# Software-pipeline depth of the code, transpose and product stages in the graph-attention layer kernel

A Trainium2 kernel in raw Bass, reviewed for correctness before it was run.

## The reference

~~~python
import numpy as np
import jax
import jax.numpy as jnp
def _softmax(x, axis=-1):
    return jax.nn.softmax(x, axis=axis)
def _gelu(x):
    return jax.nn.gelu(x, approximate=True)
def _silu(x):
    return jax.nn.silu(x)
def _sigmoid(x):
    return jax.nn.sigmoid(x)
def _layernorm(x, axis=-1, eps=1e-05):
    m = jnp.mean(x, axis=axis, keepdims=True)
    v = jnp.var(x, axis=axis, keepdims=True)
    return (x - m) / jnp.sqrt(v + eps)
def _scatter_add(tgt, idx, src, axis=0):
    return tgt.at[idx].add(src)
def _segment_sum(src, seg, n):
    return jax.ops.segment_sum(src, seg, n)
kernel_name = 'mk_adj_preln_d1_adj_r2_d8f14c'
def setup_inputs(seed: int=0):
    np.random.seed(seed)
    _w = jnp.asarray
    def _rec_inputs():
        import jax
        import jax.numpy as jnp
        _gk = jax.random.key(seed)
        x = -0.0005207 + 1.001 * jax.random.normal(jax.random.fold_in(_gk, 1), (4096, 128), jnp.float32)
        _a = jax.random.bernoulli(jax.random.fold_in(_gk, 2), 0.000488281, (4096, 4096))
        _a = jnp.logical_or(_a, jnp.swapaxes(_a, -1, -2))
        _a = jnp.logical_or(_a, jnp.eye(4096, dtype=bool))
        adj = _a.astype(jnp.int32)
        return (x, adj)
    x, adj = _rec_inputs()
    def _L0_gnn_setup():
        import jax, jax.numpy as jnp
        import numpy as np
        N = 4096
        D_IN = 128
        D_OUT = 128
        NEG_INF = -9000000000000000.0
        key = jax.random.key(seed)
        k1, k2, k3, k4 = jax.random.split(key, 4)
        node_features = jax.random.normal(k1, (N, D_IN), dtype=jnp.float32)
        adjacency_matrix = jax.random.randint(k2, (N, N), 0, 2, dtype=jnp.int32)
        W = jax.random.normal(k3, (D_OUT, D_IN), dtype=jnp.float32) / np.sqrt(D_IN)
        b_W = jnp.zeros((D_OUT,), dtype=jnp.float32)
        a_vec = jax.random.normal(k4, (2 * D_OUT,), dtype=jnp.float32) / np.sqrt(2 * D_OUT)
        b_a = jnp.zeros((1,), dtype=jnp.float32)
        return {'node_features': node_features, 'adjacency_matrix': adjacency_matrix, 'W': W, 'b_W': b_W, 'a_vec': a_vec, 'b_a': b_a}
    _L0_gnn_all = _L0_gnn_setup()
    _L0_gnn_in = {k: v for k, v in _L0_gnn_all.items() if k in ('W', 'b_W', 'a_vec', 'b_a')}
    del _L0_gnn_all
    return {'x': x, 'adj': adj, 'L0_gnn_W': _L0_gnn_in['W'], 'L0_gnn_b_W': _L0_gnn_in['b_W'], 'L0_gnn_a_vec': _L0_gnn_in['a_vec'], 'L0_gnn_b_a': _L0_gnn_in['b_a']}
def reference(x, adj, L0_gnn_W, L0_gnn_b_W, L0_gnn_a_vec, L0_gnn_b_a):
    import jax
    import jax.numpy as jnp
    def _L0_gnn_ref(node_features, adjacency_matrix, W, b_W, a_vec, b_a):
        import jax, jax.numpy as jnp
        import numpy as np
        N = 4096
        D_IN = 128
        D_OUT = 128
        NEG_INF = -9000000000000000.0
        h = node_features @ W.T + b_W
        a1, a2 = (a_vec[:D_OUT], a_vec[D_OUT:])
        e = (h @ a1)[:, None] + (h @ a2)[None, :] + b_a[0]
        e = jnp.where(e > 0, e, 0.2 * e)
        scores = jnp.where(adjacency_matrix > 0, e, jnp.float32(NEG_INF))
        attention = jax.nn.softmax(scores, axis=1)
        h_prime = attention @ h
        return h_prime
    h = jnp.maximum(_layernorm(x, axis=-1), 0.0)
    x = x + _L0_gnn_ref(h, adj, L0_gnn_W, L0_gnn_b_W, L0_gnn_a_vec, L0_gnn_b_a)
    return x
_drawn_inputs = setup_inputs
def setup_inputs(seed=0):
    import zlib
    import numpy as np
    out = dict(_drawn_inputs(seed))
    spreads = {'L0_gnn_b_W': (0.0, 0.1)}
    factors = {}
    for name, (base, spread) in spreads.items():
        noise = np.random.default_rng([zlib.crc32(name.encode()), seed]).standard_normal(out[name].shape)
        drawn = base * np.exp(spread * noise) if base else spread * noise
        out[name] = jnp.asarray(drawn.astype(out[name].dtype))
    for name, factor in factors.items():
        out[name] = (out[name] * factor).astype(out[name].dtype)
    return out
~~~

## The kernel before

This version passed the check below.

~~~python
import math
from contextlib import ExitStack
import concourse.bass as bass
from concourse import mybir
P = 128
ALU = mybir.AluOpType
ACT = mybir.ActivationFunctionType
F32 = mybir.dt.float32
I32 = mybir.dt.int32
BF16 = mybir.dt.bfloat16
F16 = mybir.dt.float16
AX_X = mybir.AxisListType.X
AX_XY = mybir.AxisListType.XY
RMAX = bass.bass_isa.ReduceOp.max
LN_EPS = 1e-5
SLOPE = 0.2
NEG_INF = -9e15
LOW_SCALE = 2048.0
SHIFT = 11 * math.log(2.0)
SHIFT_MAX = 2.75
SPREAD_MAX = 12.0
def gat_layer_kernel(nc, x, adj, W, b_W, a_vec, b_a, out):
    N, DIN = x.shape
    DOUT = W.shape[0]
    assert DIN == P and DOUT == P and N % P == 0
    NT = N // P
    NF = DOUT + 1
    BT = 8
    BC = BT * P
    NB = N // BC
    QC = N // 2
    PER = 2
    NIT = NT // PER
    LEAD = 2
    AHEAD = 3
    CT = 4
    NCH = NT // CT
    STEPS = 8
    with ExitStack() as ctx:
        def sb(name, shape, dt):
            return ctx.enter_context(nc.sbuf_tensor(name, shape, dt))
        def sem(name):
            return ctx.enter_context(nc.semaphore(name))
        adj_sb = sb("adj_sb", [P, 2 * PER, QC], I32)
        sgn = sb("sgn", [P, PER, N], BF16)
        code = sb("code", [P, PER, N], BF16)
        t_row = sb("t_row", [P, N], F32)
        ct = sb("ct", [P, 4, BC], F16)
        dt_ = sb("dt_", [P, 4, BC], F16)
        U = sb("U", [P, NT, 2 * NF], F16)
        V = sb("V", [P, NT, 2 * NF], F16)
        H = sb("H", [P, NT, NF], F32)
        x_sb = sb("x_sb", [P, NT, DIN], F32)
        Z = sb("Z", [P, NT, NF], F32)
        hT = sb("hT", [P, CT * P * 2], F32)
        fin = sb("fin", [P, PER, 2, 2 * NF], F32)
        mix = sb("mix", [P, PER, 3, DOUT], F32)
        Wn = sb("Wn", [P, DIN], F32)
        WT = sb("WT", [P, DOUT + 2], F32)
        a_sb = sb("a_sb", [P, 2], F32)
        b_col = sb("b_col", [P, 1], F32)
        b_row = sb("b_row", [P, DOUT], F32)
        ba_row = sb("ba_row", [P, 1], F32)
        ident = sb("ident", [P, P], F32)
        identb = sb("identb", [P, P], BF16)
        ones = sb("ones", [P, P], F32)
        wa2 = sb("wa2", [P, P], F32)
        bbc = sb("bbc", [P, P], F32)
        stats = sb("stats", [P, NT, 6], F32)
        mv = sb("mv", [P, NT, 2], F32)
        rstd = sb("rstd", [P, 2, NT], F32)
        cc = sb("cc", [P, 2], F32)
        scol = sb("scol", [P, NT], F32)
        negs = sb("negs", [P, NT], F32)
        tcol = sb("tcol", [P, NT], F32)
        zz = sb("zz", [P, 4, NT], F32)
        ab = sb("ab", [P, 2, NT], F32)
        ew = sb("ew", [P, 4, NT], F32)
        tmx = sb("tmx", [P, 2, NCH], F32)
        tt = sb("tt", [P, 10], F32)
        gg = sb("gg", [P, 8], F32)
        den = sb("den", [P, NT], F32)
        rg = sb("rg", [P, NT], F32)
        low_unit = sb("low_unit", [P, DOUT], F32)
        rden = sb("rden", [P, NT], F32)
        bad = sb("bad", [P, NT + 4], F32)
        flag = sb("flag", [P, 1], I32)
        c_half = sb("c_half", [P, 1], F32)
        c_one = sb("c_one", [P, 1], F32)
        c_eps = sb("c_eps", [P, 1], F32)
        uf = sb("uf", [P, 2, CT, NF], F32)
        wsq = uf[:, 0, 0, 0:DIN]
        vf = sb("vf", [P, 2, CT, NF], F32)
        vd = sb("vd", [P, 2, CT, NF], F32)
        tx = sb("tx", [P, 3], F32)
        warm = sb("warm", [P, 1], F32)
        ps_t = ctx.enter_context(nc.psum_tensor("ps_t", [P, 4, 512], F32))
        ps_a = ctx.enter_context(nc.psum_tensor("ps_a", [P, 4, 512], F32))
        def tbank(i):
            return ps_t[:, i, :].bitcast(BF16)
        s_adj = [sem(f"s_adj{i}") for i in range(2 * PER)]
        s_x = [sem(f"s_x{i}") for i in range(NCH // 2)]
        s_w = sem("s_w")
        s_cst = sem("s_cst")
        s_bbc = sem("s_bbc")
        s_wsq = sem("s_wsq")
        s_wT = sem("s_wT")
        s_wTs = sem("s_wTs")
        s_wa = sem("s_wa")
        s_was = sem("s_was")
        s_dve = sem("s_dve")
        s_act = sem("s_act")
        s_pl = sem("s_pl")
        s_g = sem("s_g")
        s_var = sem("s_var")
        s_std = sem("s_std")
        s_xn = sem("s_xn")
        s_xT = sem("s_xT")
        s_hT = sem("s_hT")
        s_h = sem("s_h")
        s_hs = sem("s_hs")
        s_tr = sem("s_tr")
        s_z = sem("s_z")
        s_ew = sem("s_ew")
        u_low = sem("u_low")
        v_scaled = sem("v_scaled")
        v_high = sem("v_high")
        v_left = sem("v_left")
        v_low = sem("v_low")
        s_b = sem("s_b")
        s_R = sem("s_R")
        s_s = sem("s_s")
        s_gate = sem("s_gate")
        s_st = sem("s_st")
        s_hd = sem("s_hd")
        s_tp = sem("s_tp")
        s_neg = sem("s_neg")
        s_ab = sem("s_ab")
        s_idb = sem("s_idb")
        s_xb = sem("s_xb")
        sgn_ready = sem("sgn_ready")
        code_ready = sem("code_ready")
        tp_ready = sem("tp_ready")
        d_ready = sem("d_ready")
        c_ready = sem("c_ready")
        mm_done = sem("mm_done")
        fin_a = sem("fin_a")
        fin_b = sem("fin_b")
        s_den = sem("s_den")
        s_rden = sem("s_rden")
        s_rg = sem("s_rg")
        p_low = sem("p_low")
        p_sum = sem("p_sum")
        p_att = sem("p_att")
        res_ready = sem("res_ready")
        s_out = sem("s_out")
        s_bad = sem("s_bad")
        s_flag = sem("s_flag")
        g_adj = sem("g_adj")
        g_dve = sem("g_dve")
        g_sc = sem("g_sc")
        g_exp = sem("g_exp")
        g_tp = sem("g_tp")
        g_ev = sem("g_ev")
        g_mm = sem("g_mm")
        g_res = sem("g_res")
        g_out = sem("g_out")
        adj_t = adj.rearrange("(g p) n -> p g n", p=P)
        x_t = x.rearrange("(g p) d -> p g d", p=P)
        out_t = out.rearrange("(g p) d -> p g d", p=P)
        def chained(eng, s):
            count = [0]
            def step(ins):
                count[0] += 1
                ins.then_inc(s, 1)
                eng.wait_ge(s, count[0])
            return step
        with nc.Block() as block:
            def rounds(eng, body, first=1):
                for it in range(first):
                    body(it)
                with eng.Fori(first, NIT - 1) as it:
                    body(it)
                body(NIT - 1)
            def past(eng, s, it, per, value):
                if isinstance(it, int):
                    if per * it + value > 0:
                        eng.wait_ge(s, per * it + value)
                else:
                    eng.wait_ge(s, it * per + value)
            def last_round(it):
                return isinstance(it, int) and it == NIT - 1
            def hooked(step, before):
                def body(it):
                    for n in range(PER * NB):
                        if isinstance(it, int) and it == 0 and n in before:
                            before[n]()
                        step(it, n)
                return body
            def finish_step(k, stage):
                return NB * (k + 1) + LEAD + stage
            def finishes(it, n, stages, finish):
                for k in range(PER):
                    for stage in stages:
                        back, at = divmod(finish_step(k, stage), PER * NB)
                        if at == n and not (isinstance(it, int) and it < back):
                            finish(it - back, k, stage)
            def finishes_after(stages, finish):
                for k in range(PER):
                    for stage in stages:
                        if finish_step(k, stage) >= PER * NB:
                            finish(NIT - 1, k, stage)
            @block.sync
            def _(sp):
                def load_x(c):
                    r = slice(2 * c * CT, 2 * (c + 1) * CT)
                    sp.dma_start(x_sb[:, r, :], x_t[:, r, :]).then_inc(s_x[c], 16)
                load_x(0)
                sp.dma_start(Wn[:], W).then_inc(s_w, 16)
                for k in range(2):
                    sp.dma_start(a_sb[:, k:k + 1], a_vec[k * P:(k + 1) * P].rearrange("(p a) -> p a", a=1)
                                 ).then_inc(s_w, 16)
                sp.dma_start(b_col[:], b_W.rearrange("(p a) -> p a", a=1)).then_inc(s_w, 16)
                for c in range(1, NCH // 2):
                    load_x(c)
                sp.dma_start(ba_row[:], b_a.rearrange("(a n) -> a n", a=1).to_broadcast([P, 1])).then_inc(s_b, 16)
                sp.dma_start(b_row[:], b_W.rearrange("(a n) -> a n", a=1).to_broadcast([P, DOUT])).then_inc(s_b, 16)
                for h in range(2 * PER):
                    sp.dma_start(adj_sb[:, h, :],
                                 adj_t[:, h // 2, (h % 2) * QC:(h % 2 + 1) * QC]).then_inc(s_adj[h], 16)
                def load(it):
                    tile = [sp.snap(it * PER + k) if not isinstance(it, int) else it * PER + k for k in range(PER)]
                    for h in range(2 * PER):
                        past(sp, sgn_ready, it, 2 * PER, h + 1 - 2 * PER)
                        sp.dma_start(adj_sb[:, h:h + 1, :],
                                     adj_t[:, bass.ds(tile[h // 2], 1), (h % 2) * QC:(h % 2 + 1) * QC]
                                     ).then_inc(s_adj[h], 16)
                def store(it):
                    first = it * PER if isinstance(it, int) else sp.snap(it * PER)
                    past(sp, res_ready, it, PER, PER)
                    sp.dma_start(out_t[:, bass.ds(first, PER), :],
                                 Z[:, bass.ds(first, PER), 0:DOUT]).then_inc(s_out, 16)
                load(1)
                with sp.Fori(2, NIT) as it:
                    load(it)
                    store(it - 2)
                store(NIT - 2)
                store(NIT - 1)
                sp.wait_ge(s_out, 16 * NIT)
            @block.scalar
            def _(act):
                def signs(it, h):
                    past(act, s_adj[h], it, 16, 16)
                    past(act, code_ready, it, PER * NB, 2 * h + 2 - PER * NB)
                    nc.scalar.activation(sgn[:, h // 2, (h % 2) * QC:(h % 2 + 1) * QC], adj_sb[:, h, :], ACT.Sign,
                                         bias=c_half[:, 0:1]).then_inc(sgn_ready, 1)
                def c_part(it, n):
                    past(act, d_ready, it, PER * NB, n + 1)
                    past(act, mm_done, it, PER * NB, n + 1 - 4)
                    nc.scalar.activation(ct[:, n % 4, :], tbank(n % 4), ACT.Relu,
                                         bias=c_one[:, 0:1]).then_inc(c_ready, 1)
                def finish(it, k, stage):
                    past(act, mm_done, it, PER * NB, NB * (k + 1))
                    past(act, res_ready, it, PER, k + 1 - PER)
                    nc.scalar.activation(fin[:, k, 0, :], ps_a[:, 2 * k, 0:2 * NF], ACT.Copy,
                                         scale=ab[:, 0, bass.ds(it * PER + k, 1)]).then_inc(fin_a, 1)
                def relu_chunk(c):
                    act.wait_ge(s_xT, c + 1)
                    if c >= 2:
                        act.wait_ge(s_h, c - 1)
                    nc.scalar.activation(hT[:, (c % 2) * 512:(c % 2) * 512 + 512], ps_t[:, c % 2, :],
                                         ACT.Relu).then_inc(s_hT, 1)
                def take_chunk(c):
                    act.wait_ge(s_h, c + 1)
                    nc.scalar.activation(t_row[:, c * 512:(c + 1) * 512], ps_t[:, 2 + c % 2, :],
                                         ACT.Identity, bias=cc[:, 1:2]).then_inc(s_tr, 1)
                    act.wait_ge(s_st, c + 1)
                    k = 2 * (c % 2)
                    nc.scalar.activation(
                        H[:, c * CT:(c + 1) * CT, 0:DOUT].rearrange("p (k a) n -> p k a n", k=2),
                        ps_a[:, k:k + 2, 0:2 * (DOUT + 2)].rearrange("p k (a n) -> p k a n", a=2)[:, :, :, 0:DOUT],
                        ACT.Copy).then_inc(s_hs, 1)
                def high(c):
                    act.wait_ge(v_scaled, c + 1)
                    nc.scalar.activation(V[:, c * CT:(c + 1) * CT, 0:NF], vf[:, c % 2], ACT.Copy).then_inc(v_high, 1)
                def low(c):
                    act.wait_ge(v_left, c + 1)
                    nc.scalar.activation(V[:, c * CT:(c + 1) * CT, NF:2 * NF], vd[:, c % 2], ACT.Copy,
                                         scale=LOW_SCALE).then_inc(v_low, 1)
                def std(q):
                    r = slice(2 * CT * q, 2 * CT * (q + 1))
                    act.wait_ge(s_var, q + 1)
                    nc.scalar.activation(rstd[:, 0, r], mv[:, r, 1], ACT.Sqrt, bias=c_eps[:, 0:1]).then_inc(s_std, 1)
                def weights(q):
                    r = slice(2 * CT * q, 2 * CT * (q + 1))
                    if q == 0:
                        act.wait_ge(s_R, 1)
                    act.wait_ge(s_st, 2 * q + 2)
                    nc.scalar.activation(ew[:, 0, r], tcol[:, r], ACT.Exp, bias=tt[:, 2:3]).then_inc(s_ew, 1)
                    nc.scalar.activation(ew[:, 1, r], tcol[:, r], ACT.Exp, bias=tt[:, 3:4],
                                         scale=SLOPE).then_inc(s_ew, 1)
                def row_factors():
                    act.wait_ge(s_z, 2)
                    nc.scalar.activation(ab[:, 0, :], zz[:, 1, :], ACT.Exp)
                    nc.scalar.activation(ab[:, 1, :], zz[:, 3, :], ACT.Exp).then_inc(s_ab, 1)
                act.wait_ge(s_cst, 1)
                std(0)
                act.wait_ge(s_wsq, 1)
                nc.scalar.activation(gg[:, 1:2], gg[:, 0:1], ACT.Sqrt).then_inc(s_wsq, 1)
                relu_chunk(0)
                act.wait_ge(s_was, 3)
                after = {
                    2: [(high, 0)],
                    3: [(weights, 1), (high, 1), (low, 0)],
                    4: [(lambda h: signs(0, h), 0), (high, 2), (low, 1)],
                    5: [(weights, 2), (high, 3), (low, 2)],
                    6: [(lambda h: signs(0, h), 1), (high, 4), (low, 3)],
                    7: [(weights, 3), (lambda h: signs(0, h), 2)],
                }
                for c in range(NCH):
                    if c == 0:
                        std(1)
                    if c + 1 < NCH:
                        relu_chunk(c + 1)
                    take_chunk(c)
                    if c < 2:
                        std(c + 2)
                    if c == 1:
                        weights(0)
                    for piece, at in after.get(c, []):
                        piece(at)
                def split_v(*pieces):
                    for kind, c in pieces:
                        kind(c)
                before = {
                    0: lambda: split_v((high, 5), (low, 4)),
                    1: lambda: split_v((high, 6), (low, 5)),
                    2: lambda: split_v((high, 7), (low, 6), (low, 7)),
                    3: row_factors,
                }
                def step(it, n):
                    if n % 2 == 0:
                        h = n // 2 + AHEAD
                        if h < 2 * PER:
                            signs(it, h)
                        elif not last_round(it):
                            signs(it + 1, h - 2 * PER)
                    c_part(it, n)
                    finishes(it, n, [0], finish)
                rounds(act, hooked(step, before), first=2)
                finishes_after([0], finish)
            @block.vector
            def _(dve):
                step_ = chained(dve, s_dve)
                def codes(it, n):
                    past(dve, sgn_ready, it, 2 * PER, n // 2 + 1)
                    past(dve, tp_ready, it, PER * NB, n + 1 - PER * NB)
                    r = slice((n % NB) * BC, (n % NB + 1) * BC)
                    nc.vector.scalar_tensor_tensor(code[:, n // NB, r], t_row[:, r],
                                                   negs[:, bass.ds(it * PER + n // NB, 1)],
                                                   sgn[:, n // NB, r], ALU.is_gt, ALU.add).then_inc(code_ready, 1)
                def d_part(it, n):
                    past(dve, tp_ready, it, PER * NB, n + 1)
                    past(dve, mm_done, it, PER * NB, n + 1 - 4)
                    nc.vector.tensor_scalar(dt_[:, n % 4, :], tbank(n % 4), 1.0, None,
                                            ALU.is_equal).then_inc(d_ready, 1)
                def finish(it, k, stage):
                    g = bass.ds(it * PER + k, 1)
                    if stage == 1:
                        past(dve, fin_a, it, PER, k + 1)
                        nc.vector.scalar_tensor_tensor(fin[:, k, 1, :], ps_a[:, 2 * k + 1, 0:2 * NF],
                                                       ab[:, 1, g], fin[:, k, 0, :],
                                                       ALU.mult, ALU.add).then_inc(fin_b, 1)
                    elif stage == 2:
                        past(dve, fin_b, it, PER, k + 1)
                        nc.vector.scalar_tensor_tensor(den[:, g], fin[:, k, 1, 2 * NF - 1:2 * NF], 1.0 / LOW_SCALE,
                                                       fin[:, k, 1, DOUT:NF], ALU.mult, ALU.add).then_inc(s_den, 1)
                    elif stage == 3:
                        past(dve, s_den, it, PER, k + 1)
                        nc.vector.reciprocal(rden[:, g], den[:, g]).then_inc(s_rden, 1)
                    else:
                        past(dve, s_rden, it, PER, k + 1)
                        nc.vector.tensor_scalar(rg[:, g], rden[:, g], gg[:, 3:4], None,
                                                ALU.mult).then_inc(s_rg, 1)
                def statistics(q):
                    dve.wait_ge(s_x[q], 16)
                    for g in range(2 * CT * q, 2 * CT * (q + 1)):
                        last = nc.vector.bn_stats(stats[:, g, :], x_sb[:, g, :])
                    step_(last)
                    for g in range(2 * CT * q, 2 * CT * (q + 1)):
                        last = nc.vector.bn_aggr(mv[:, g, :], stats[:, g, :])
                    last.then_inc(s_var, 1)
                def inverse(q):
                    r = slice(2 * CT * q, 2 * CT * (q + 1))
                    dve.wait_ge(s_std, q + 1)
                    step_(nc.vector.reciprocal(rstd[:, 1, r], rstd[:, 0, r]))
                def normalise(c):
                    for g in range(c * CT, (c + 1) * CT):
                        last = nc.vector.tensor_scalar(Z[:, g, 0:DIN], x_sb[:, g, :], mv[:, g, 0:1],
                                                       rstd[:, 1, g:g + 1], ALU.subtract, ALU.mult)
                    last.then_inc(s_xn, 1)
                def s_and_t(c):
                    k = 2 * (c % 2)
                    r = slice(c * CT, (c + 1) * CT)
                    v = ps_a[:, k:k + 2, 0:2 * (DOUT + 2)].rearrange("p k (a n) -> p k a n", a=2)
                    dve.wait_ge(s_h, c + 1)
                    nc.vector.tensor_scalar(scol[:, r].rearrange("p (k a) -> p k a", k=2), v[:, :, :, DOUT],
                                            cc[:, 0:1], None, ALU.add).then_inc(s_s, 1)
                    nc.vector.tensor_scalar(tcol[:, r].rearrange("p (k a) -> p k a", k=2), v[:, :, :, DOUT + 1],
                                            cc[:, 1:2], None, ALU.add).then_inc(s_st, 1)
                    dve.wait_ge(s_s, c + 1)
                    nc.vector.tensor_scalar(negs[:, r], scol[:, r], -1.0, None, ALU.mult).then_inc(s_neg, 1)
                def split_u(c):
                    r = slice(c * CT, (c + 1) * CT)
                    dve.wait_ge(s_ew, 2 * (c // 2) + 2)
                    dve.wait_ge(s_hs, c + 1)
                    step_(nc.vector.tensor_tensor(uf[:, 0], H[:, r, :],
                                                  ew[:, 0, r].to_broadcast([P, CT, NF]), ALU.mult))
                    step_(nc.vector.tensor_copy(U[:, r, 0:NF], uf[:, 0]))
                    if c >= 1:
                        dve.wait_ge(u_low, c)
                    step_(nc.vector.tensor_tensor(uf[:, 1], uf[:, 0], U[:, r, 0:NF], ALU.subtract))
                    nc.vector.tensor_scalar(U[:, r, NF:2 * NF], uf[:, 1], LOW_SCALE, None, ALU.mult).then_inc(u_low, 1)
                statistics(0)
                dve.wait_ge(s_w, 64)
                step_(nc.vector.tensor_tensor(wsq, Wn[:], Wn[:], ALU.mult))
                nc.vector.tensor_reduce(gg[:, 0:1], wsq, AX_X, ALU.add).then_inc(s_wsq, 1)
                dve.wait_ge(s_cst, 1)
                nc.vector.tensor_scalar(bbc[:], ones[:], b_col[:, 0:1], None, ALU.mult).then_inc(s_bbc, 1)
                nc.vector.tensor_scalar(H[:, :, DOUT], ones[:, 0:NT], 1.0, None, ALU.mult).then_inc(s_hd, 1)
                inverse(0)
                normalise(0)
                dve.wait_ge(s_wsq, 2)
                nc.vector.tensor_scalar(gg[:, 2:3], gg[:, 1:2], 1.01 * float(DIN) ** 0.5, 1e-30,
                                        ALU.mult, ALU.max).then_inc(s_g, 1)
                normalise(1)
                dve.wait_ge(s_g, 2)
                step_(nc.vector.reciprocal(gg[:, 6:7], gg[:, 3:4]))
                dve.wait_ge(s_wT, 1)
                nc.vector.tensor_scalar(WT[:, 0:DOUT], ps_a[:, 0, 0:DOUT], gg[:, 6:7], None, ALU.mult).then_inc(s_wTs, 1)
                dve.wait_ge(s_wa, 1)
                nc.vector.tensor_copy(WT[:, DOUT:DOUT + 2], ps_a[:, 1, 0:2]).then_inc(s_was, 1)
                nc.vector.tensor_scalar(wa2[:], ones[:], ps_a[:, 1, 1:2], None, ALU.mult).then_inc(s_was, 1)
                step_(nc.vector.tensor_copy(cc[:], ps_a[:, 2, 0:2]))
                dve.wait_ge(s_b, 32)
                nc.vector.tensor_tensor(cc[:, 0:1], cc[:, 0:1], ba_row[:], ALU.add).then_inc(s_was, 1)
                dve.wait_ge(s_was, 3)
                def scale_point():
                    dve.wait_ge(s_tp, 2)
                    nc.vector.tensor_scalar(tt[:, 2:3], tx[:, 0:1], -1.0, SHIFT, ALU.mult, ALU.add)
                    nc.vector.tensor_scalar(tt[:, 3:4], tx[:, 0:1], -SLOPE, SHIFT, ALU.mult, ALU.add).then_inc(s_R, 1)
                def batch_codes(n):
                    dve.wait_ge(s_neg, 1)
                    dve.wait_ge(s_tr, 2 * n + 2)
                    codes(0, n)
                def first_maximum():
                    dve.wait_ge(s_st, 1)
                    nc.vector.tensor_reduce(tt[:, 0:1], tcol[:, 0:CT], AX_X, ALU.max).then_inc(s_tp, 1)
                def rest(q):
                    statistics(q)
                    inverse(q)
                def both(c):
                    normalise(c)
                    normalise(c + 1)
                rest(1)
                both(2)
                s_and_t(0)
                first_maximum()
                statistics(2)
                s_and_t(1)
                scale_point()
                inverse(2)
                both(4)
                statistics(3)
                s_and_t(2)
                inverse(3)
                both(6)
                split_u(0)
                s_and_t(3)
                split_u(1)
                s_and_t(4)
                split_u(2)
                s_and_t(5)
                split_u(3)
                batch_codes(0)
                s_and_t(6)
                split_u(4)
                batch_codes(1)
                s_and_t(7)
                split_u(5)
                dve.wait_ge(s_st, NCH)
                nc.vector.tensor_reduce(tt[:, 4:5], tcol[:], AX_X, ALU.max)
                nc.vector.tensor_reduce(tt[:, 5:6], tcol[:], AX_X, ALU.min, negate=True).then_inc(s_tp, 1)
                dve.wait_ge(s_neg, NCH)
                dve.wait_ge(s_tr, NCH)
                def row_exponents():
                    dve.wait_ge(s_tp, 4)
                    step_(nc.vector.tensor_tensor(tt[:, 6:7], tx[:, 1:2], tx[:, 0:1], ALU.subtract))
                    nc.vector.tensor_scalar(tt[:, 7:8], tt[:, 6:7], SLOPE, None, ALU.mult)
                    nc.vector.tensor_tensor(tt[:, 8:9], tx[:, 1:2], tx[:, 2:3], ALU.add)
                    nc.vector.tensor_scalar(zz[:, 0, :], scol[:], tx[:, 1:2], 1.0 - SLOPE, ALU.add, ALU.mult)
                    step_(nc.vector.tensor_scalar(zz[:, 2, :], scol[:], tx[:, 1:2], SLOPE - 1.0, ALU.add, ALU.mult))
                    nc.vector.tensor_scalar(zz[:, 1, :], zz[:, 0, :], 0.0, tt[:, 6:7], ALU.min,
                                            ALU.subtract).then_inc(s_z, 1)
                    nc.vector.tensor_scalar(zz[:, 3, :], zz[:, 2, :], 0.0, tt[:, 7:8], ALU.min,
                                            ALU.subtract).then_inc(s_z, 1)
                    nc.vector.tensor_scalar(bad[:, NT:NT + 1], tt[:, 8:9], SPREAD_MAX, -1.0, ALU.is_le, ALU.mult)
                    nc.vector.tensor_scalar(bad[:, NT + 1:NT + 2], tt[:, 6:7], SHIFT_MAX, -1.0, ALU.is_le,
                                            ALU.mult).then_inc(s_gate, 1)
                def step(it, n):
                    if n + LEAD < PER * NB:
                        codes(it, n + LEAD)
                    elif not last_round(it):
                        codes(it + 1, n + LEAD - PER * NB)
                    d_part(it, n)
                    finishes(it, n, [1, 2, 3, 4], finish)
                before = {1: lambda: split_u(6), 2: lambda: (split_u(7), row_exponents())}
                rounds(dve, hooked(step, before))
                finishes_after([1, 2, 3, 4], finish)
                dve.wait_ge(s_den, NT)
                dve.wait_ge(s_gate, 1)
                nc.vector.tensor_scalar(bad[:, 0:NT], den[:], 0.0, -1.0, ALU.is_gt, ALU.mult).then_inc(s_bad, 1)
                dve.wait_ge(s_bad, 1)
                nc.vector.tensor_reduce(bad[:, NT + 2:NT + 3], bad[:, 0:NT + 2], AX_X, ALU.max).then_inc(s_bad, 1)
                dve.wait_ge(s_bad, 3)
                nc.vector.tensor_scalar(flag[:], bad[:, NT + 3:NT + 4], 1.0, None, ALU.add).then_inc(s_flag, 1)
            @block.gpsimd
            def _(pool):
                step = chained(pool, s_pl)
                nc.gpsimd.memset(ones[:], 1.0)
                nc.gpsimd.memset(c_half[:], -0.5)
                nc.gpsimd.memset(c_one[:], -1.0)
                nc.gpsimd.memset(c_eps[:], LN_EPS)
                step(nc.gpsimd.memset(ident[:], 0.0))
                nc.gpsimd.affine_select(out=ident[:], in_=ident[:], compare_op=ALU.not_equal, fill=1.0,
                                        base=0, pattern=[[-1, P]], channel_multiplier=1).then_inc(s_cst, 1)
                pool.wait_ge(s_cst, 1)
                nc.gpsimd.tensor_copy(identb[:], ident[:]).then_inc(s_idb, 1)
                nc.gpsimd.memset(low_unit[:], 1.0 / LOW_SCALE).then_inc(s_idb, 1)
                pool.wait_ge(s_g, 1)
                nc.gpsimd.partition_all_reduce(gg[:, 3:4], gg[:, 2:3], P, RMAX).then_inc(s_g, 1)
                pool.wait_ge(s_tp, 1)
                nc.gpsimd.partition_all_reduce(tx[:, 0:1], tt[:, 0:1], P, RMAX).then_inc(s_tp, 1)
                def scale_v(c):
                    r = slice(c * CT, (c + 1) * CT)
                    pool.wait_ge(s_ew, 2 * (c // 2) + 2)
                    pool.wait_ge(s_hs, c + 1)
                    if c >= 2:
                        pool.wait_ge(v_left, c - 1)
                    nc.gpsimd.tensor_tensor(vf[:, c % 2], H[:, r, :],
                                            ew[:, 1, r].to_broadcast([P, CT, NF]), ALU.mult).then_inc(v_scaled, 1)
                def left_v(c):
                    pool.wait_ge(v_high, c + 1)
                    if c >= 2:
                        pool.wait_ge(v_low, c - 1)
                    nc.gpsimd.tensor_tensor(vd[:, c % 2], vf[:, c % 2], V[:, c * CT:(c + 1) * CT, 0:NF],
                                            ALU.subtract).then_inc(v_left, 1)
                pool.wait_ge(s_hd, 1)
                scale_v(0)
                for c in range(NCH):
                    if c + 1 < NCH:
                        scale_v(c + 1)
                    left_v(c)
                pool.wait_ge(s_tp, 3)
                nc.gpsimd.partition_all_reduce(tx[:, 1:3], tt[:, 4:6], P, RMAX).then_inc(s_tp, 1)
                pool.wait_ge(s_xn, NCH)
                pool.wait_ge(s_b, 32)
                for q in range(NCH // 2):
                    r = slice(2 * CT * q, 2 * CT * (q + 1))
                    nc.gpsimd.tensor_tensor(x_sb[:, r, :], x_sb[:, r, :],
                                            b_row[:].rearrange("p (a n) -> p a n", a=1).to_broadcast([P, 2 * CT, DIN]),
                                            ALU.add).then_inc(s_xb, 1)
                pool.wait_ge(s_idb, 2)
                pool.wait_ge(s_xb, NCH // 2)
                with pool.Fori(0, NIT) as it:
                    for k in range(PER):
                        g = bass.ds(it * PER + k, 1)
                        pool.wait_ge(fin_b, it * PER + k + 1)
                        nc.gpsimd.tensor_tensor(mix[:, k, 0, :], fin[:, k, 1, NF:2 * NF - 1], low_unit[:],
                                                ALU.mult).then_inc(p_low, 1)
                        pool.wait_ge(p_low, it * PER + k + 1)
                        nc.gpsimd.tensor_tensor(mix[:, k, 1, :], mix[:, k, 0, :],
                                                fin[:, k, 1, 0:DOUT], ALU.add).then_inc(p_sum, 1)
                        pool.wait_ge(p_sum, it * PER + k + 1)
                        pool.wait_ge(s_rg, it * PER + k + 1)
                        nc.gpsimd.tensor_tensor(mix[:, k, 2, :], mix[:, k, 1, :],
                                                rg[:, g].to_broadcast([P, DOUT]), ALU.mult).then_inc(p_att, 1)
                        pool.wait_ge(p_att, it * PER + k + 1)
                        nc.gpsimd.tensor_tensor(Z[:, g, 0:DOUT], mix[:, k, 2:3, :], x_sb[:, g, :],
                                                ALU.add).then_inc(res_ready, 1)
                pool.wait_ge(s_bad, 2)
                nc.gpsimd.partition_all_reduce(bad[:, NT + 3:NT + 4], bad[:, NT + 2:NT + 3], P,
                                               RMAX).then_inc(s_bad, 1)
            @block.tensor
            def _(pe):
                def transposes(it, n):
                    past(pe, code_ready, it, PER * NB, n + 1)
                    past(pe, c_ready, it, PER * NB, n + 1 - 4)
                    for j in range(BT):
                        col = (n % NB) * BC + j * P
                        ins = nc.tensor.transpose(tbank(n % 4)[:, j * P:(j + 1) * P],
                                                  code[:, n // NB, col:col + P], identb[:])
                    ins.then_inc(tp_ready, 1)
                def products(it, n):
                    k = n // NB
                    past(pe, c_ready, it, PER * NB, n + 1)
                    if isinstance(it, int) and it == 0 and n < NB:
                        pe.wait_ge(u_low, 2 * n + 2)
                        pe.wait_ge(v_low, 2 * n + 2)
                    if n % NB == 0:
                        past(pe, fin_b, it, PER, k + 1 - PER)
                    for j in range(BT):
                        jt = (n % NB) * BT + j
                        for m, (part, data) in enumerate(((ct, U), (dt_, V))):
                            ins = nc.tensor.matmul(ps_a[:, 2 * k + m, 0:2 * NF], part[:, n % 4, j * P:(j + 1) * P],
                                                   data[:, jt, :], start=(jt == 0), stop=(jt == NT - 1))
                    ins.then_inc(mm_done, 1)
                pe.wait_ge(s_cst, 1)
                pe.wait_ge(s_w, 64)
                nc.tensor.transpose(ps_a[:, 0, 0:P], Wn[:], ident[:]).then_inc(s_wT, 1)
                pe.wait_ge(s_bbc, 1)
                nc.tensor.matmul(ps_a[:, 1, 0:2], Wn[:], a_sb[:], start=True, stop=True)
                nc.tensor.matmul(ps_a[:, 2, 0:2], bbc[:], a_sb[:], start=True, stop=True).then_inc(s_wa, 1)
                def turn_chunk(c):
                    pe.wait_ge(s_xn, c + 1)
                    if c >= 2:
                        pe.wait_ge(s_hT, c - 1)
                    for j in range(CT):
                        last = nc.tensor.transpose(ps_t[:, c % 2, j * P:(j + 1) * P],
                                                   Z[:, c * CT + j, 0:DIN], ident[:])
                    last.then_inc(s_xT, 1)
                turn_chunk(0)
                pe.wait_ge(s_was, 3)
                pe.wait_ge(s_wTs, 1)
                for c in range(NCH):
                    if c + 1 < NCH:
                        turn_chunk(c + 1)
                    pe.wait_ge(s_hT, c + 1)
                    if c >= 2:
                        pe.wait_ge(s_hs, c - 1)
                        pe.wait_ge(s_tr, c - 1)
                    h = hT[:, (c % 2) * 512:(c % 2) * 512 + 512]
                    for j in range(CT):
                        at = (j % 2) * (DOUT + 2)
                        nc.tensor.matmul(ps_a[:, 2 * (c % 2) + j // 2, at:at + DOUT + 2],
                                         h[:, j * P:(j + 1) * P], WT[:], start=(j % 2 == 0), stop=(j % 2 == 1),
                                         skip_group_check=True)
                    nc.tensor.matmul(ps_t[:, 2 + c % 2, :], wa2[:], h, start=True, stop=True).then_inc(s_h, 1)
                pe.wait_ge(s_idb, 2)
                pe.wait_ge(s_tr, NCH)
                pe.wait_ge(s_hs, NCH)
                def step(it, n):
                    if n + LEAD < PER * NB:
                        transposes(it, n + LEAD)
                    elif not last_round(it):
                        transposes(it + 1, n + LEAD - PER * NB)
                    products(it, n)
                for n in range(LEAD):
                    transposes(0, n)
                rounds(pe, hooked(step, {}))
        with nc.Block() as block:
            halves = [adj_sb[:, 0:2, :].rearrange("p a n -> p (a n)"),
                      adj_sb[:, 2:4, :].rearrange("p a n -> p (a n)").bitcast(F32),
                      sgn[:, :, :].rearrange("p a n -> p (a n)").bitcast(F32)]
            conn, score, keep = halves
            pT = hT
            acc = ps_a[:, 0, 0:NF]
            def needed(eng):
                return eng.value_load(flag[0:1, 0:1], min_val=0, max_val=1)
            @block.gpsimd
            def _(pool):
                with pool.If(needed(pool) > 0):
                    with pool.Fori(0, NT) as g:
                        pool.dma_start(conn, adj_t[:, bass.ds(g, 1), :]).then_inc(g_adj, 16)
                        pool.wait_ge(g_res, g + 1)
                        pool.dma_start(out_t[:, bass.ds(g, 1), :], Z[:, bass.ds(g, 1), 0:DOUT]).then_inc(g_out, 16)
                        pool.wait_ge(g_out, g * 16 + 16)
            @block.vector
            def _(dve):
                with dve.If(needed(dve) > 0):
                    with dve.Fori(0, NT) as g:
                        g1 = bass.ds(g, 1)
                        done = [0]
                        def step(ins):
                            done[0] += 1
                            ins.then_inc(g_dve, 1)
                            dve.wait_ge(g_dve, g * STEPS + done[0])
                        dve.wait_ge(g_adj, g * 16 + 16)
                        step(nc.vector.tensor_scalar(score, t_row[:], scol[:, g1], None, ALU.add))
                        step(nc.vector.scalar_tensor_tensor(score, score, SLOPE, score, ALU.mult, ALU.max))
                        step(nc.vector.tensor_scalar(keep, conn, 0.0, None, ALU.is_gt))
                        step(nc.vector.tensor_tensor(score, score, keep, ALU.mult))
                        step(nc.vector.tensor_scalar(keep, keep, -1.0, -NEG_INF, ALU.add, ALU.mult))
                        step(nc.vector.tensor_tensor(score, score, keep, ALU.add))
                        nc.vector.tensor_reduce(tt[:, 9:10], score, AX_X, ALU.max, negate=True).then_inc(g_sc, 1)
                        dve.wait_ge(g_mm, g * (NT // 4) + NT // 4)
                        step(nc.vector.reciprocal(rden[:, g1], den[:, g1]))
                        step(nc.vector.tensor_scalar(rg[:, g1], rden[:, g1], gg[:, 3:4], None, ALU.mult))
                        nc.vector.scalar_tensor_tensor(Z[:, g1, 0:DOUT], ps_a[:, 0:1, 0:DOUT], rg[:, g1],
                                                       x_sb[:, g1, :], ALU.mult, ALU.add).then_inc(g_res, 1)
                        assert done[0] == STEPS
            @block.scalar
            def _(act):
                with act.If(needed(act) > 0):
                    with act.Fori(0, NT) as g:
                        act.wait_ge(g_sc, g + 1)
                        nc.scalar.activation(keep, score, ACT.Exp, bias=tt[:, 9:10],
                                             accum_out=den[:, bass.ds(g, 1)]).then_inc(g_exp, 1)
                        for q in range(NT // 4):
                            act.wait_ge(g_tp, g * (NT // 4) + q + 1)
                            nc.scalar.activation(pT[:, 0:512], ps_t[:, 0, :], ACT.Copy).then_inc(g_ev, 1)
                            act.wait_ge(g_mm, g * (NT // 4) + q + 1)
            @block.tensor
            def _(pe):
                with pe.If(needed(pe) > 0):
                    with pe.Fori(0, NT) as g:
                        pe.wait_ge(g_exp, g + 1)
                        for q in range(NT // 4):
                            for j in range(4):
                                ins = nc.tensor.transpose(ps_t[:, 0, j * P:(j + 1) * P],
                                                          keep[:, (4 * q + j) * P:(4 * q + j + 1) * P], ident[:])
                            ins.then_inc(g_tp, 1)
                            pe.wait_ge(g_ev, g * (NT // 4) + q + 1)
                            for j in range(4):
                                jt = 4 * q + j
                                ins = nc.tensor.matmul(acc[:, 0:DOUT], pT[:, j * P:(j + 1) * P], H[:, jt, 0:DOUT],
                                                       start=(jt == 0), stop=(jt == NT - 1))
                            ins.then_inc(g_mm, 1)
                        pe.wait_ge(g_res, g + 1)
_INS = ["x", "adj", "L0_gnn_W", "L0_gnn_b_W", "L0_gnn_a_vec", "L0_gnn_b_a"]
def kernel(**inputs):
    import numpy as np
    import concourse.bacc as bacc
    from concourse.bass_utils import run_bass_kernel_spmd
    nc = bacc.Bacc("TRN2", target_bir_lowering=False, num_devices=1)
    arrays, args = {}, []
    for name in _INS:
        a = np.ascontiguousarray(inputs[name])
        arrays[f"in_{name}"] = a
        args.append(nc.dram_tensor(f"in_{name}", a.shape, mybir.dt.from_np(a.dtype), kind="ExternalInput").ap())
    out = nc.dram_tensor("out", arrays["in_x"].shape, mybir.dt.float32, kind="ExternalOutput").ap()
    gat_layer_kernel(nc, *args, out)
    r = run_bass_kernel_spmd(nc, [arrays], core_ids=[0])
    return r.results[0]["out"]
~~~

## The change

The main loop turns adjacency signs and score comparisons into bf16 codes on VectorE, transposes them on TensorE, splits them into two masks, and multiplies the masks with the weighted features. `LEAD` sets how many 1024-column batches the code and transpose stages run ahead of the products. Raising it from 2 to 3 uses more of the four transpose banks, so TensorE has more work queued while ScalarE and VectorE evacuate earlier batches. The row-finishing stages follow through `finish_step`, which is also expressed in `LEAD`.

~~~diff
--- before.py
+++ after.py
@@ -30,9 +30,9 @@
     NB = N // BC
     QC = N // 2
     PER = 2
     NIT = NT // PER
-    LEAD = 2
+    LEAD = 3
     AHEAD = 3
     CT = 4
     NCH = NT // CT
     STEPS = 8
~~~

## The check

The check is the build for the chip, then a run in the instruction-level simulator with its race detector on. The run must end, and the outputs must be finite and agree with the reference within bounds. The ways it can end:

A. it passes
B. a data race: two accesses to the same memory (SBUF, PSUM or DRAM) that nothing orders, a PSUM bank conflict among them
C. a semaphore race: a wait that different increments can meet, or an increment or clear that is not ordered with a wait and can change what the wait sees
D. deadlock or hang: instructions wait on each other for ever, whether the build finds the cycle, the simulator stops, or the run times out
E. NaN or inf turns up in an output or on the way
F. wrong values: finite, but they differ from the reference by more than the check allows
G. a read of memory that was never written or still holds another tile's data, or an access out of bounds
H. the build refuses the kernel: no space, an operand or instruction that the hardware rules do not allow, or a check of the builder such as low-precision accumulation
I. the chip stops the program with an error

## The review, before the run

Sizes: NT = 32, NB = 4, PER = 2, NIT = 16. Each round therefore has 8 steps, and there are 128 batches in all.

**Transpose banks (`ps_t`, 4 banks).** At step n TensorE now writes batch n+3 into bank (n-1)%4.
- `past(pe, c_ready, it, PER * NB, n + 1 - 4)`, called with n+3, waits for `c_ready` >= n, so `c_part(n-1)` has finished.
- `c_part` itself waits on `d_ready`, so the VectorE read is finished too.
- Four banks suffice for a lead of 3. The same-bank rule on the Trainium skill's PSUM page is kept.
- Start-up use of banks 2 and 3 is closed by `pe.wait_ge(s_tr, NCH)`.

**`ct` and `dt_`.** Both are indexed n%4 and guarded by `mm_done` >= n-3. The change does not touch this.

**`sgn`.** At the even step n, `signs` waits for `code_ready` >= n, which VectorE reaches several steps earlier. The three signs issued in the prologue cover `codes(0, 3)` and `codes(0, 4)`, which need 2 and 3. This is safe.

**Finish stages.**
- For k=0 the stages now fall at steps 7, 8, 9, 10 and 11; for k=1 at 11 to 15. `divmod` and `finishes_after` handle both.
- The k=0 stage 1 moves to step 0 of the next round. There `products(it+1, 0)` waits for `fin_b` >= 2·it+1.
- VectorE reaches that finish after `d_part(it+1, 0)`, which needs only transposes already issued and `mm_done` >= 8·it+5. No cycle arises.
- The k=1 stage 1 at step 12 is likewise reached before TensorE blocks on it.

**Prologue of the code stage: least trust.** Two engines fill the pipeline before the rounds.
- TensorE uses the constant: `for n in range(LEAD): transposes(0, n)`, now batches 0, 1 and 2.
- VectorE does not. Its prologue spells out `batch_codes(0)` and `batch_codes(1)` and nothing more.
- VectorE's first in-round call is `codes(it, n + LEAD)` at n=0, which is now `codes(0, 3)`.

With `LEAD = 2` the sequence was 0, 1, 2, 3, and so on. Now it is 0, 1, 3, 4, and so on. `codes(0, 2)` is never issued, so `code[:, 0, 2048:3072]` has no writer in round 0.

The semaphore does not protect the read. `transposes(0, 2)` waits for `code_ready` >= 3, and the third increment comes from `codes(0, 3)`. TensorE then passes and transposes eight 128-column blocks that nobody wrote.

`code` is a dedicated SBUF tensor. Its next write to that range is `codes(1, 2)`, issued at VectorE step 7 and held behind `tp_ready` >= 3. The read therefore meets never-written memory, which the simulator fills with NaN. Nothing races, because later waits are only stricter by one count.

**Consequences further on.** If the read were tolerated, `Relu` of the NaN codes could carry NaN into `ct` and the tile-0 sums.

There is also a hang. VectorE issues 2 prologue codes plus 125 in the rounds, 127 in all. `transposes(15, 7)` waits for `code_ready` >= 128, so TensorE would stop there. The intermediate rounds still move: after VectorE step v the count is v+3, and TensorE step n needs n+4, which step n+1 supplies. The hang therefore comes only at the end, long after the bad read.

The exact fallback does not rescue the run. A NaN in `den` would fail `is_gt` and raise `flag`, but the first block never finishes.

**Other points.** Shapes, dtypes and SBUF space are unchanged. `u_low` and `v_low` still gate the first four products. `row_exponents` still precedes `row_factors`, and both precede the first finish.

The first event is the unwritten read. The doubt is whether the simulator reports it as that, as a NaN, or only through the later hang.

A 2%, B 2%, C 1%, D 24%, E 25%, F 2%, G 42%, H 1%, I 1%.

Forecast: G

## The result

The version produced NaN or inf.

~~~text
NonfiniteError: ps_t has 131072 nan elements, 100%
~~~

## The repair

A later version passed the same check. Against the failing version:

~~~diff
--- before.py
+++ after.py
@@ -31,7 +31,7 @@
     QC = N // 2
     PER = 2
     NIT = NT // PER
-    LEAD = 3
+    LEAD = 2
     AHEAD = 3
     CT = 4
     NCH = NT // CT
@@ -188,6 +188,14 @@
                         eng.wait_ge(s, per * it + value)
                 else:
                     eng.wait_ge(s, it * per + value)
+            def place(it, n):
+                return (n % PER, n // PER) if isinstance(it, int) and it == 0 else divmod(n, NB)
+            def step_of(it, k, b):
+                return PER * b + k if isinstance(it, int) and it == 0 else NB * k + b
+            def half_place(it, o):
+                return (o % PER, o // PER) if isinstance(it, int) and it == 0 else divmod(o, 2)
+            def half_order(it, k, half):
+                return PER * half + k if isinstance(it, int) and it == 0 else 2 * k + half
             def last_round(it):
                 return isinstance(it, int) and it == NIT - 1
             def hooked(step, before):
@@ -197,18 +205,20 @@
                             before[n]()
                         step(it, n)
                 return body
-            def finish_step(k, stage):
-                return NB * (k + 1) + LEAD + stage
+            def finish_step(it, k, stage):
+                return step_of(it, k, NB - 1) + 1 + LEAD + stage
             def finishes(it, n, stages, finish):
-                for k in range(PER):
-                    for stage in stages:
-                        back, at = divmod(finish_step(k, stage), PER * NB)
-                        if at == n and not (isinstance(it, int) and it < back):
-                            finish(it - back, k, stage)
+                for back in (1, 0):
+                    if isinstance(it, int) and it < back:
+                        continue
+                    for k in range(PER):
+                        for stage in stages:
+                            if finish_step(it - back, k, stage) == back * PER * NB + n:
+                                finish(it - back, k, stage)
             def finishes_after(stages, finish):
                 for k in range(PER):
                     for stage in stages:
-                        if finish_step(k, stage) >= PER * NB:
+                        if finish_step(NIT - 1, k, stage) >= PER * NB:
                             finish(NIT - 1, k, stage)
             @block.sync
             def _(sp):
@@ -225,13 +235,14 @@
                     load_x(c)
                 sp.dma_start(ba_row[:], b_a.rearrange("(a n) -> a n", a=1).to_broadcast([P, 1])).then_inc(s_b, 16)
                 sp.dma_start(b_row[:], b_W.rearrange("(a n) -> a n", a=1).to_broadcast([P, DOUT])).then_inc(s_b, 16)
-                for h in range(2 * PER):
-                    sp.dma_start(adj_sb[:, h, :],
-                                 adj_t[:, h // 2, (h % 2) * QC:(h % 2 + 1) * QC]).then_inc(s_adj[h], 16)
+                for o in range(2 * PER):
+                    k, half = half_place(0, o)
+                    sp.dma_start(adj_sb[:, 2 * k + half, :],
+                                 adj_t[:, k, half * QC:(half + 1) * QC]).then_inc(s_adj[2 * k + half], 16)
                 def load(it):
                     tile = [sp.snap(it * PER + k) if not isinstance(it, int) else it * PER + k for k in range(PER)]
                     for h in range(2 * PER):
-                        past(sp, sgn_ready, it, 2 * PER, h + 1 - 2 * PER)
+                        past(sp, sgn_ready, it, 2 * PER, half_order(it - 1, h // 2, h % 2) + 1 - 2 * PER)
                         sp.dma_start(adj_sb[:, h:h + 1, :],
                                      adj_t[:, bass.ds(tile[h // 2], 1), (h % 2) * QC:(h % 2 + 1) * QC]
                                      ).then_inc(s_adj[h], 16)
@@ -249,10 +260,12 @@
                 sp.wait_ge(s_out, 16 * NIT)
             @block.scalar
             def _(act):
-                def signs(it, h):
-                    past(act, s_adj[h], it, 16, 16)
-                    past(act, code_ready, it, PER * NB, 2 * h + 2 - PER * NB)
-                    nc.scalar.activation(sgn[:, h // 2, (h % 2) * QC:(h % 2 + 1) * QC], adj_sb[:, h, :], ACT.Sign,
+                def signs(it, o):
+                    k, half = half_place(it, o)
+                    past(act, s_adj[2 * k + half], it, 16, 16)
+                    if not (isinstance(it, int) and it == 0):
+                        past(act, code_ready, it, PER * NB, step_of(it - 1, k, 2 * half + 1) + 1 - PER * NB)
+                    nc.scalar.activation(sgn[:, k, half * QC:(half + 1) * QC], adj_sb[:, 2 * k + half, :], ACT.Sign,
                                          bias=c_half[:, 0:1]).then_inc(sgn_ready, 1)
                 def c_part(it, n):
                     past(act, d_ready, it, PER * NB, n + 1)
@@ -260,7 +273,7 @@
                     nc.scalar.activation(ct[:, n % 4, :], tbank(n % 4), ACT.Relu,
                                          bias=c_one[:, 0:1]).then_inc(c_ready, 1)
                 def finish(it, k, stage):
-                    past(act, mm_done, it, PER * NB, NB * (k + 1))
+                    past(act, mm_done, it, PER * NB, step_of(it, k, NB - 1) + 1)
                     past(act, res_ready, it, PER, k + 1 - PER)
                     nc.scalar.activation(fin[:, k, 0, :], ps_a[:, 2 * k, 0:2 * NF], ACT.Copy,
                                          scale=ab[:, 0, bass.ds(it * PER + k, 1)]).then_inc(fin_a, 1)
@@ -310,12 +323,13 @@
                 relu_chunk(0)
                 act.wait_ge(s_was, 3)
                 after = {
+                    0: [(lambda o: signs(0, o), 0)],
                     2: [(high, 0)],
-                    3: [(weights, 1), (high, 1), (low, 0)],
-                    4: [(lambda h: signs(0, h), 0), (high, 2), (low, 1)],
-                    5: [(weights, 2), (high, 3), (low, 2)],
-                    6: [(lambda h: signs(0, h), 1), (high, 4), (low, 3)],
-                    7: [(weights, 3), (lambda h: signs(0, h), 2)],
+                    3: [(weights, 1), (low, 0), (high, 1)],
+                    4: [(low, 1)],
+                    5: [(weights, 2), (high, 2)],
+                    6: [(lambda o: signs(0, o), 1), (low, 2), (high, 3)],
+                    7: [(weights, 3), (low, 3)],
                 }
                 for c in range(NCH):
                     if c == 0:
@@ -333,10 +347,12 @@
                     for kind, c in pieces:
                         kind(c)
                 before = {
-                    0: lambda: split_v((high, 5), (low, 4)),
-                    1: lambda: split_v((high, 6), (low, 5)),
-                    2: lambda: split_v((high, 7), (low, 6), (low, 7)),
-                    3: row_factors,
+                    0: lambda: signs(0, 2),
+                    1: lambda: split_v((high, 4), (low, 4)),
+                    2: lambda: split_v((high, 5), (low, 5)),
+                    3: lambda: split_v((high, 6), (low, 6)),
+                    4: lambda: split_v((high, 7), (low, 7)),
+                    5: row_factors,
                 }
                 def step(it, n):
                     if n % 2 == 0:
@@ -353,12 +369,14 @@
             def _(dve):
                 step_ = chained(dve, s_dve)
                 def codes(it, n):
-                    past(dve, sgn_ready, it, 2 * PER, n // 2 + 1)
-                    past(dve, tp_ready, it, PER * NB, n + 1 - PER * NB)
-                    r = slice((n % NB) * BC, (n % NB + 1) * BC)
-                    nc.vector.scalar_tensor_tensor(code[:, n // NB, r], t_row[:, r],
-                                                   negs[:, bass.ds(it * PER + n // NB, 1)],
-                                                   sgn[:, n // NB, r], ALU.is_gt, ALU.add).then_inc(code_ready, 1)
+                    k, b = place(it, n)
+                    past(dve, sgn_ready, it, 2 * PER, half_order(it, k, b // 2) + 1)
+                    if not (isinstance(it, int) and it == 0):
+                        past(dve, tp_ready, it, PER * NB, step_of(it - 1, k, b) + 1 - PER * NB)
+                    r = slice(b * BC, (b + 1) * BC)
+                    nc.vector.scalar_tensor_tensor(code[:, k, r], t_row[:, r],
+                                                   negs[:, bass.ds(it * PER + k, 1)],
+                                                   sgn[:, k, r], ALU.is_gt, ALU.add).then_inc(code_ready, 1)
                 def d_part(it, n):
                     past(dve, tp_ready, it, PER * NB, n + 1)
                     past(dve, mm_done, it, PER * NB, n + 1 - 4)
@@ -451,7 +469,7 @@
                     nc.vector.tensor_scalar(tt[:, 3:4], tx[:, 0:1], -SLOPE, SHIFT, ALU.mult, ALU.add).then_inc(s_R, 1)
                 def batch_codes(n):
                     dve.wait_ge(s_neg, 1)
-                    dve.wait_ge(s_tr, 2 * n + 2)
+                    dve.wait_ge(s_tr, 2 * place(0, n)[1] + 2)
                     codes(0, n)
                 def first_maximum():
                     dve.wait_ge(s_st, 1)
@@ -475,19 +493,15 @@
                 s_and_t(2)
                 inverse(3)
                 both(6)
+                s_and_t(3)
                 split_u(0)
-                s_and_t(3)
+                s_and_t(4)
                 split_u(1)
-                s_and_t(4)
-                split_u(2)
                 s_and_t(5)
-                split_u(3)
                 batch_codes(0)
                 s_and_t(6)
-                split_u(4)
                 batch_codes(1)
                 s_and_t(7)
-                split_u(5)
                 dve.wait_ge(s_st, NCH)
                 nc.vector.tensor_reduce(tt[:, 4:5], tcol[:], AX_X, ALU.max)
                 nc.vector.tensor_reduce(tt[:, 5:6], tcol[:], AX_X, ALU.min, negate=True).then_inc(s_tp, 1)
@@ -514,8 +528,10 @@
                         codes(it + 1, n + LEAD - PER * NB)
                     d_part(it, n)
                     finishes(it, n, [1, 2, 3, 4], finish)
-                before = {1: lambda: split_u(6), 2: lambda: (split_u(7), row_exponents())}
-                rounds(dve, hooked(step, before))
+                before = {1: lambda: split_u(2), 2: lambda: split_u(3), 3: lambda: split_u(4),
+                          4: lambda: split_u(5), 5: lambda: split_u(6), 6: lambda: split_u(7),
+                          7: row_exponents}
+                rounds(dve, hooked(step, before), first=2)
                 finishes_after([1, 2, 3, 4], finish)
                 dve.wait_ge(s_den, NT)
                 dve.wait_ge(s_gate, 1)
@@ -596,21 +612,22 @@
                 def transposes(it, n):
                     past(pe, code_ready, it, PER * NB, n + 1)
                     past(pe, c_ready, it, PER * NB, n + 1 - 4)
+                    k, b = place(it, n)
                     for j in range(BT):
-                        col = (n % NB) * BC + j * P
+                        col = b * BC + j * P
                         ins = nc.tensor.transpose(tbank(n % 4)[:, j * P:(j + 1) * P],
-                                                  code[:, n // NB, col:col + P], identb[:])
+                                                  code[:, k, col:col + P], identb[:])
                     ins.then_inc(tp_ready, 1)
                 def products(it, n):
-                    k = n // NB
+                    k, b = place(it, n)
                     past(pe, c_ready, it, PER * NB, n + 1)
-                    if isinstance(it, int) and it == 0 and n < NB:
-                        pe.wait_ge(u_low, 2 * n + 2)
-                        pe.wait_ge(v_low, 2 * n + 2)
-                    if n % NB == 0:
+                    if isinstance(it, int) and it == 0:
+                        pe.wait_ge(u_low, 2 * b + 2)
+                        pe.wait_ge(v_low, 2 * b + 2)
+                    if b == 0:
                         past(pe, fin_b, it, PER, k + 1 - PER)
                     for j in range(BT):
-                        jt = (n % NB) * BT + j
+                        jt = b * BT + j
                         for m, (part, data) in enumerate(((ct, U), (dt_, V))):
                             ins = nc.tensor.matmul(ps_a[:, 2 * k + m, 0:2 * NF], part[:, n % 4, j * P:(j + 1) * P],
                                                    data[:, jt, :], start=(jt == 0), stop=(jt == NT - 1))
~~~

## Which parts matter

Each of these was run through the same check:

- only the part of the repair at lines 34 to 191 (from `LEAD = 3`) of the failing version: passed the check

## Why

The constant `LEAD` is used by both sides of a pipeline, but only one side's prologue follows it. TensorE fills with `for n in range(LEAD): transposes(0, n)`, so with 3 it transposes batches 0, 1 and 2 before the rounds. VectorE fills with two written-out calls, `batch_codes(0)` and `batch_codes(1)`. Its first in-round call is `codes(it, n + LEAD)` at n = 0, which is now `codes(0, 3)`. `codes(0, 2)` is never issued, so `code[:, 0, 2048:3072]` has no writer before its first read.

The semaphore only counts. `transposes(0, 2)` waits for `code_ready` >= 3. The prologue gives two increments and `codes(0, 3)` gives the third, so TensorE passes and reads the unwritten columns. The next writer of that range, `codes(1, 2)`, waits for `tp_ready` >= 3 and so comes after the read.

Never-written SBUF is NaN in the simulator. Eight transposes carry 128 × 128 NaN blocks each into `tbank(2)`. The numbers match the message: one bank as bf16 is 128 × 1024 = 131072 elements. Only `d_part` and `c_part` touch a bank of `ps_t` in that shape. The prologue's whole-bank accesses, such as `ps_t[:, c % 2, :]`, cover 128 × 512 = 65536 fp32 elements.

`c_part(0, 2)` waits for `d_ready` >= 3, so `d_part(0, 2)` is the first whole-bank reader. It is therefore the likely place of the report. The tool names no instruction, so this rests on size and order.

A second consequence lies behind it and was not run. VectorE issues 2 + 15·8 + 5 = 127 codes, while `transposes(15, 7)` waits for 128.

In the repair, `LEAD = 2` removes the fault. VectorE's sequence becomes 0, 1, 2, 3 again, `codes(0, 2)` at step 0 writes the columns that `transposes(0, 2)` reads (in the full repair `place` makes these `code[:, 0, 1024:2048]`), and the count reaches 128. This is a cure, since the missing write now happens.

The part run alone covers lines 34 to 191. It holds that line and the new helpers `place`, `step_of`, `half_place` and `half_order`. The lines that call the helpers are outside the part, so the helpers do nothing there. The part passed, so `LEAD = 2` alone accounts for the pass.

The rest of the repair has nothing to do with the fault. It interleaves the two tiles of round 0, rewrites the finish schedule, and moves `signs`, `high`, `low` and `split_u`.

Keeping `LEAD = 3` and adding `batch_codes(2)` after `split_u(5)` would also supply the missing write and the 128th increment (not run). Whether a lead of 3 is otherwise sound is not settled by any run above.

## On a chip

Yes. The chip would transpose whatever bytes `code` held there, so the first tile's sums would rest on them, and TensorE would then wait for ever on `code_ready` >= 128 with 127 increments issued. This rests on the code's counts and on the Trainium skill's page on debugging hangs, which lists unsatisfiable semaphore waits as a cause; no chip run is shown.

## The review in hindsight

The review named the cause exactly: `codes(0, 2)` is never issued, and `codes(0, 3)` supplies the increment that lets `transposes(0, 2)` through. The deciding step was setting TensorE's `range(LEAD)` beside VectorE's two spelled-out `batch_codes` calls.

It chose G where the result was E. "The first event is the unwritten read." is true; the step that went wrong is going from it to G, which took it as likeliest that the simulator would report the read itself. The review had already written that this is memory "which the simulator fills with NaN", and the message names `ps_t`, not `code`, so here the filled read went through and showed up as a value.

Following the value one stage further would have pointed to E. The transposes do write bank 2 of `ps_t`, so its next reader meets written PSUM that holds NaN. The review looked for the NaN at `Relu`. `c_part` waits on `d_ready`, so `d_part` reads the bank first.

Its count of 127 against 128, and its argument that the rounds before the end still move, agree with the code. They rightly put the hang after the bad read.

## What to carry to other kernels

When a pipeline depth constant changes, list the first few batch numbers each engine issues, prologue included, and look for a prologue written out by hand for the old depth. A counting semaphore does not say which batch was produced: a skipped batch lets the consumer through on the next one's increment. Compare total increments with the last wait as well, and follow an unwritten SBUF read to its next consumer, because in this run the message was about NaN in `ps_t`, not about the read of `code`.
